# A change to a kernel

A Trainium2 kernel in raw Bass for eight cores. Each change is traced through the code before it is run; then its result is given, and at the end why.

## The inputs

From the reference program:

~~~python
kernel_name = 'mk_prb_d1_jaxref_1024_d50ef4'
~~~

The reference program's inputs, by name, type and shape, before any split over the cores:

~~~text
L0_attn_x: float32 [8, 2048, 1024]
L0_attn_down_w: float32 [1024, 512]
L0_attn_down_b: float32 [512]
L0_attn_up_w: float32 [512, 1024]
L0_attn_up_b: float32 [1024]
L0_attn_norm1_w: float32 [512]
L0_attn_norm2_w: float32 [1024]
L0_attn_qkv1_w: float32 [256, 768]
L0_attn_qkv1_b: float32 [768]
L0_attn_proj1_w: float32 [256, 256]
L0_attn_proj1_b: float32 [256]
L0_attn_rpb1: float32 [19, 8]
L0_attn_qkv2_w: float32 [256, 768]
L0_attn_qkv2_b: float32 [768]
L0_attn_proj2_w: float32 [256, 256]
L0_attn_proj2_b: float32 [256]
L0_attn_rpb2: float32 [39, 8]
L0_attn_ffn_w1: float32 [1024, 2048]
L0_attn_ffn_b1: float32 [2048]
L0_attn_ffn_w2: float32 [2048, 1024]
L0_attn_ffn_b2: float32 [1024]
L0_ffn_rw1: float32 [1024, 1024]
L0_ffn_rb1: float32 [1024]
L0_ffn_rw2: float32 [1024, 8]
L0_ffn_rb2: float32 [8]
L0_ffn_ew1: float32 [8, 1024, 2048]
L0_ffn_eb1: float32 [8, 2048]
L0_ffn_ew2: float32 [8, 2048, 1024]
L0_ffn_eb2: float32 [8, 1024]
~~~

## The kernel

This version passes the check below. Parts that the changes do not touch are left out, as marked.

~~~python
import numpy as np
import ml_dtypes
from contextlib import ExitStack
import concourse.bass as bass
import concourse.mybir as mybir
from concourse.bass_utils import run_bass_kernel_spmd
F32 = mybir.dt.float32
BF16 = mybir.dt.bfloat16
U32 = mybir.dt.uint32
AF = mybir.ActivationFunctionType
ALU = mybir.AluOpType
AX = mybir.AxisListType
BFNP = ml_dtypes.bfloat16
T = 2048
D = 1024
NTC = 16
NNT = 4
QSCALE = 0.17677669529663687
BLK = 256
CAP = [4, 3, 3, 3, 3, 3, 2, 2]
NPOS = 23
ORDER = [0, 1, 2, 6, 7, 3, 4, 5]
SEQ = [ORDER.index(g) for g in range(8)] + [8]
POS = [(g, i) for g in ORDER for i in range(CAP[g])]
START = [POS.index((g, 0)) for g in range(8)]
RING = 27
NONE = 64.0
NCH = 18
NTILE = 36
WINDOW = [10, 20]
SHIFT = [5, 10]
XIW = 2080
NPAD = [2, 12]
def _pack_vec(v, chunks):
    return np.ascontiguousarray(np.asarray(v, np.float32).reshape(chunks, 128).T)
def _bias_tile(rpb, w, G):
    n = G * w
    coords = np.arange(w)
    ridx = coords[:, None] - coords[None, :] + w - 1
    out = np.full((8, n, n), -30000.0, np.float32)
    for g in range(G):
        sl = slice(g * w, (g + 1) * w)
        for h in range(8):
            out[h][sl, sl] = np.asarray(rpb, np.float32)[ridx, h]
    return np.ascontiguousarray(np.concatenate(list(out), axis=1))
def _wrap_mask(w):
    lab = np.arange(w) < w // 2
    am = np.where(lab[:, None] != lab[None, :], -100.0, 0.0).astype(np.float32)
    return np.ascontiguousarray(np.tile(am, (1, 8)))
def _w1_rows(w):
    w = np.asarray(w, np.float32)
    n = w.shape[0]
    return np.ascontiguousarray(
        w.reshape(n, 8, 128, 8, 256).transpose(0, 3, 2, 1, 4)).reshape(n * 1024, 2048)
def _w2_rows(w):
    w = np.asarray(w, np.float32)
    n = w.shape[0]
    return np.ascontiguousarray(
        w.reshape(n, 4, 4, 128, 2, 512).transpose(0, 4, 1, 3, 2, 5)).reshape(n * 1024, 2048)
def _route_consts():
# ... lines 61 to 67 left out
    r[:, 40:88] = np.tile(np.arange(2, 8), 8)
    r[:, 88:136] = np.repeat(e, 6) - NONE
    r[:, 136:168] = np.tile(np.arange(4), 8)
# ... lines 71 to 73 left out
    r[:, 256:288] = np.tile(np.arange(16), 2)
# ... lines 75 to 78 left out
F_PACK = [("rtc", 288), ("dbc", 4), ("n1c", 4), ("n2c", 8), ("ubc", 8), ("qb1", 4), ("qb2", 4),
          ("pb1", 2), ("pb2", 2), ("fb1c", 16), ("rb1c", 8), ("rb2r", 8), ("epsc", 2), ("eb1c", 128)]
F_COL = {}
# ... lines 82 to 85 left out
F_ALL = _n
def build_consts(inp):
    c = {}
    f = {}
    c["cb"] = np.concatenate(
        [np.eye(128), np.ones((128, 128)), np.triu(np.ones((128, 128)), 1),
         np.full((128, 128), 1.0 / 512), np.full((128, 128), 1.0 / 1024),
         np.tile(np.arange(128), (128, 1))], axis=1).astype(BFNP)
# ... lines 94 to 132 left out
BRANCH = {
# ... lines 134 to 138 left out
WSHAPES = {
# ... lines 140 to 146 left out
def build_nc():
    nc = bass.Bass("TRN2", target_bir_lowering=False)
    es = ExitStack()
    xd = nc.dram_tensor("x", [T, D], F32, kind="ExternalInput")
    outd = nc.dram_tensor("out", [T, D], F32, kind="ExternalOutput")
    CN = {}
    for n, (shp, dt) in {**BRANCH, **WSHAPES}.items():
        CN[n] = nc.dram_tensor(n, shp, dt, kind="ExternalInput")
    XR = nc.dram_tensor("XR", [T, D], BF16, kind="Internal")
    YG = nc.dram_tensor("YG", [NPOS * BLK, D], BF16, kind="Internal")
    XND = nc.dram_tensor("XND", [128, 8 * 2048], BF16, kind="Internal")
    SIZE = {F32: 4, BF16: 2, U32: 4}
    top = 229344
    KB = 1024
    def at(name, shape, dt, off):
        nbytes = int(np.prod(shape[1:])) * SIZE[dt]
        assert off % 32 == 0 and off + nbytes <= top, (name, off, nbytes)
        t = nc.alloc_sbuf_tensor_at(name, shape, dt, offset=off)
        return t, off + (nbytes + 31) // 32 * 32
# ... lines 166 to 177 left out
    CF, o = at("CF", [128, F_ALL], F32, o)
    CB, o = at("CB", [128, 768], BF16, o)
    DUM, o = at("DUM", [128, 8], F32, o)
    XI, o = at("XI", [128, 4 * XIW], BF16, o)
# ... lines 182 to 184 left out
    p, _ = ring, None
# ... lines 186 to 188 left out
    RT = {}
# ... lines 190 to 192 left out
    PS, _ = at("PSB", [128, 192], F32, q)
    RT["TMB"], _ = at("r_TMB", [128, 256], F32, q + KB)
    HV, q = at("HV", [128, 32 * 92], BF16, q)
    CPI, _ = at("CPI", [128, 768], BF16, q)
    OHH, q = at("OHH", [128, 32 * 46], BF16, q)
    CMP, q = at("CMP", [128, 1536], BF16, q)
    DPM, _ = at("DPM", [128, 768], BF16, q)
    EBT, _ = at("EBT", [128, 512], F32, q)
# ... lines 201 to 210 left out
    WQ = [None, None]
    WPJ = [None, None]
    CS = {}
# ... lines 214 to 231 left out
    RSTD, _ = at("RSTD", [128, 4 * 512], F32, tmp)
# ... lines 233 to 248 left out
    XNR = [None, None]
    XNR[0], p = at("XNR0", [128, 8 * 512], BF16, p)
    XA = [None, None]
# ... lines 252 to 260 left out
    PF = es.enter_context(nc.psum_tensor("PF", [128, 4096], F32))
    def bank(i):
        return PF[:, 512 * i: 512 * i + 512]
    def bank16(i):
        return bank(i).bitcast(BF16)
# ... lines 266 to 268 left out
    XA3 = [XA[s][:, :].rearrange("p (c x) -> p c x", c=8) for s in range(2)]
    ident, ones, tri = CB[:, 0:128], CB[:, 128:256], CB[:, 256:384]
    mean512, mean1024, count = CB[:, 384:512], CB[:, 512:640], CB[:, 640:768]
    def cs(n, a, b):
        return CF[:, F_COL[n] + a: F_COL[n] + b]
    def cap(n, col, *dims):
        return bass.AP(CF, F_COL[n] + col, [[F_ALL, 128]] + [list(d) for d in dims])
    def sem(name):
        return es.enter_context(nc.semaphore(name))
# ... lines 278 to 297 left out
    low_s, high_s, ix_ps, idx_s, eb1h_s = (sem("low"), sem("high"), sem("ix_ps"), sem("idx"),
                                           sem("eb1h"))
    pick_s, rk_ps, rk_s, rows_s, wix_s, cix_s, eb1p_s = (
        sem("pick"), sem("rk_ps"), sem("rk"), sem("rows"), sem("wix"), sem("cix"), sem("eb1p"))
    dn_ps, xi_s, xs_ps = sem("dn_ps"), sem("xi"), sem("xs_ps")
# ... lines 303 to 314 left out
    TILES = []
# ... lines 316 to 324 left out
    UPC = [0]
    for g in range(NTILE):
        UPC.append(UPC[-1] + 2 * len(TILES[g][4]))
    UPTOT = UPC[NTILE]
    KC = [8 * (c + 1) + 8 * ((c + 1) // 9) for c in range(NCH)]
    def place(g, c):
        return (16 * SEQ[g] + c) % RING
    loads = [0] * RING
    LANDED = {}
# ... lines 334 to 343 left out
    def chunk(g, c):
        return WR[:, 2048 * place(g, c): 2048 * place(g, c) + 2048]
# ... lines 346 to 348 left out
    def _(e):
        def x_in(tc):
            p4 = tc % 4
            if tc >= 4:
                e.wait_ge(xnt_s, tc - 3)
            e.dma_start(XST[:, 1024 * p4: 1024 * p4 + 1024],
                        xd.ap()[128 * tc: 128 * tc + 128, :]).then_inc(d_x[p4], 16)
        def row_out(tc):
            e.wait_ge(xnt_s, tc + 1)
            e.dma_start(XR.ap()[128 * tc: 128 * tc + 128, :],
                        XNT[:, 1024 * tc: 1024 * tc + 1024]).then_inc(d_xr, 16)
        x_in(0)
        e.dma_start(CB[:, :], CN["cb"].ap()).then_inc(d_cb, 16)
        x_in(1)
        e.dma_start(CF[:, :], CN["cf"].ap()).then_inc(d_cf, 16)
# ... lines 364 to 373 left out
        def block_out(p):
            for t in range(2):
                e.wait_ge(y_s, 4 * p + 3 + t)
                e.dma_start(YG.ap()[BLK * p + 128 * t: BLK * p + 128 * t + 128, :],
                            YS[:, 1024 * t: 1024 * t + 1024]).then_inc(d_ys[t], 16)
        def xn_in(nt):
            e.dma_start(XNR3[nt % 2][:, :, :],
                        XND.ap().rearrange("p (c x) -> p c x", c=8)[
                            :, :, 512 * nt: 512 * nt + 512]).then_inc(d_xnr[nt % 2], 16)
        for p in range(NPOS):
            if p == NCH + 2:
                e.wait_ge(up_in, UPTOT)
                e.wait_ge(d_xn, 16)
                xn_in(0)
            elif p == NPOS - 2:
                e.wait_ge(tp_ps, 2 * NPOS)
                xn_in(1)
            block_out(p)
        e.wait_ge(l2_ps, 8 * NPOS)
        for tc in range(3):
            e.dma_start(XT[:, 1024 * tc: 1024 * tc + 1024],
                        xd.ap()[128 * tc: 128 * tc + 128, :]).then_inc(d_xt[tc], 16)
        for tc in range(NTC):
            b = tc % 3
            if tc in (2, 6):
                e.wait_ge(xa2_s, 8 * (tc // 4 + 1))
                xn_in(tc // 4 + 2)
            e.wait_ge(o_s, 2 * tc + 2)
            e.dma_start(outd.ap()[128 * tc: 128 * tc + 128, :],
                        XT[:, 1024 * b: 1024 * b + 1024]).then_inc(d_out[b], 16)
            if tc + 3 < NTC:
                e.wait_ge(d_out[b], 16 * (tc // 3 + 1))
                e.dma_start(XT[:, 1024 * b: 1024 * b + 1024],
                            xd.ap()[128 * (tc + 3): 128 * (tc + 3) + 128, :]).then_inc(d_xt[b], 16)
        for b in range(3):
            e.wait_ge(d_out[b], 16 * len(range(b, NTC, 3)))
    @block.gpsimd
    def _(e):
        def load(dst, src, k, s):
            e.dma_start(dst[:, :].rearrange("p (k m) -> p k m", k=k),
                        CN[src].ap().rearrange("(k p) m -> p k m", p=128)).then_inc(s, 16)
        last_row, last_token, last_weight = (e.to_reg(NPOS * BLK - 1), e.to_reg(T - 1),
                                             e.to_reg(8191))
        e.wait_ge(d_x[1], 16)
        for j in range(4):
            e.dma_start(WR1[:, :].rearrange("p (k m) -> p k m", k=8)[:, :, 256 * j: 256 * j + 256],
                        CN["r1w"].ap().rearrange("(k p) m -> p k m", p=128)[
                            :, :, 256 * j: 256 * j + 256]).then_inc(d_r1[j], 16)
        load(WR2, "r2w", 8, d_r2)
        e.wait_ge(xnt_s, 12)
        load(WDOWN, "dw", 8, d_down)
        load(WQ[0], "q1w", 2, d_q[0])
        load(WQ[1], "q2w", 2, d_q[1])
        load(WPJ[0], "p1w", 2, d_p[0])
        load(WPJ[1], "p2w", 2, d_p[1])
        e.dma_start(B2R[:, :], CN["b2r"].ap()).then_inc(d_b2, 16)
        def fetch(s):
            g, c = (ORDER + [8])[s // 16], s % 16
            src = ("e1w" if c < 8 else "e2w") if g < 8 else ("f1w" if c < 8 else "f2w")
            if g < 8:
                e.indirect_dma_start(
                    chunk(g, c), None, CN[src].ap(),
                    bass.IndirectOffsetOnAxis(ap=WIX[:, 8 * g + c % 8: 8 * g + c % 8 + 1], axis=0),
                    bounds_check=last_weight, oob_is_err=False).then_inc(d_ring[s % RING], 16)
            else:
                e.dma_start(chunk(g, c),
                            CN[src].ap()[128 * (c % 8): 128 * (c % 8) + 128, :]).then_inc(
                                d_ring[s % RING], 16)
        def refetch(p, c):
            g, i = POS[p]
            j = 8 * (4 * g + i) + c % 8
            e.indirect_dma_start(
                chunk(g, c), None, CN["e1w" if c < 8 else "e2w"].ap(),
                bass.IndirectOffsetOnAxis(ap=CIX[:, j: j + 1], axis=0),
                bounds_check=last_weight, oob_is_err=False).then_inc(d_ring[place(g, c)], 16)
        def released(p, c):
            g, i = POS[p]
            if i < CAP[g] - 1:
                refetch(p + 1, c)
            elif c < 5 and 16 * SEQ[g] + c + RING < 144:
                fetch(16 * SEQ[g] + c + RING)
            if c >= 5 and i == (1 if SEQ[g] == 7 else 0):
                if p == 0 and c == 11:
                    e.wait_ge(eb1p_s, 1)
                fetch(16 * SEQ[g] - 16 + c + RING)
        def block_in(p, t):
            if t == 0 and p >= 2:
                e.wait_ge(tp_ps, 2 * p - 2)
            at_ = 2048 * (p % 2) + 1024 * t
            e.indirect_dma_start(
                XBT[:, at_: at_ + 1024], None, XR.ap(),
                bass.IndirectOffsetOnAxis(ap=IDX[:, 2 * p + t: 2 * p + t + 1], axis=0),
                bounds_check=last_token, oob_is_err=False).then_inc(d_xb[p % 2], 16)
        e.wait_ge(wix_s, 1)
        for s in range(8):
            fetch(s)
        e.wait_ge(d_xr, 16 * NTC)
        e.wait_ge(dn_ps, 16)
        e.wait_ge(d_xn, 16)
        e.wait_ge(idx_s, 1)
        block_in(0, 0)
        block_in(0, 1)
        for s in range(8, 16):
            fetch(s)
        block_in(1, 0)
        block_in(1, 1)
        e.wait_ge(xs_ps, 4)
        block_in(2, 0)
        block_in(2, 1)
        e.wait_ge(cix_s, 1)
        for p in range(NPOS):
            if p == NCH + 2:
                e.wait_ge(up_in, UPTOT)
                load(WUP, "uw", 4, d_up)
            for c in range(14, 16):
                if p:
                    e.wait_ge(l1_ps, 16 * p + 2 * (c - 14) + 2)
                    released(p - 1, c)
            for c in range(6):
                e.wait_ge(l1_ps, 16 * p + 2 * c + 6)
                released(p, c)
            for c in range(6, 14):
                e.wait_ge(l2_ps, 8 * p + c - 5)
                released(p, c)
                if p + 3 < NPOS and c in (8, 10):
                    block_in(p + 3, c // 2 - 4)
        for t in range(2):
            e.wait_ge(d_ys[t], 16 * NPOS)
        for tc in range(NTC):
            if tc >= 2:
                e.wait_ge(yx_s, 2 * tc - 2)
            for j in range(2):
                s = 2 * (tc % 2) + j
                e.indirect_dma_start(
                    YB[:, 1024 * s: 1024 * s + 1024], None, YG.ap(),
                    bass.IndirectOffsetOnAxis(ap=ROWS[:, 16 * j + tc: 16 * j + tc + 1], axis=0),
                    bounds_check=last_row, oob_is_err=False).then_inc(d_yb[tc % 2], 16)
    @block.tensor
    def _(e):
        def turn(tc):
            e.wait_ge(xnt_s, tc + 1)
            if tc >= 2:
                e.wait_ge(xn_s, tc - 1)
            for fc in range(8):
                i = e.transpose(bank16(6 + tc % 2)[:, 128 * fc: 128 * fc + 128],
                                XNT[:, 1024 * tc + 128 * fc: 1024 * tc + 128 * fc + 128], ident)
            i.then_inc(xt_ps, 1)
        def route1(nt):
            e.wait_ge(xn_s, 4 * nt + 4)
            for m in range(8):
                n = 8 * nt + m
                if n < 8 and n % 2 == 0:
                    e.wait_ge(d_r1[m // 2], 16)
                if n >= 2:
                    e.wait_ge(g1_s, n - 1)
                for k in range(8):
                    i = e.matmul(bank(n % 2), WR1[:, 1024 * k + 128 * m: 1024 * k + 128 * m + 128],
                                 XN3[:, k, 512 * nt: 512 * nt + 512], start=(k == 0), stop=(k == 7))
                i.then_inc(r_ps, 1)
        def route2(nt):
            e.wait_ge(g1_s, 8 * nt + 8)
            for tc in range(4 * nt, 4 * nt + 4):
                for k in range(8):
                    i = e.matmul(bank(2)[:, 8 * tc: 8 * tc + 8],
                                 G1[:, 2048 * k + 128 * tc: 2048 * k + 128 * tc + 128],
                                 WR2[:, 8 * k: 8 * k + 8], start=(k == 0), stop=(k == 7))
                i.then_inc(lg_ps, 1)
        def down(nt):
            for m in range(4):
                n = 4 * nt + m
                if n >= 2:
                    e.wait_ge(xi_s, n - 1)
                else:
                    e.wait_ge(g1_s, 32)
                for k in range(8):
                    i = e.matmul(bank(n % 2), WDOWN[:, 512 * k + 128 * m: 512 * k + 128 * m + 128],
                                 XN3[:, k, 512 * nt: 512 * nt + 512], start=(k == 0), stop=(k == 7))
                i.then_inc(dn_ps, 1)
        def ranks():
            e.wait_ge(pick_s, 1)
            e.matmul(bank(3)[:, 0:128], tri, AB[:, 64:192], start=True, stop=False)
            e.matmul(bank(3)[:, 0:128], ones, PB1[:, 56:184], start=False, stop=True)
            e.matmul(bank(3)[:, 128:136], ones, PB1[:, 184:192],
                     start=True, stop=True).then_inc(rk_ps, 1)
        def mean_squares(nt):
            if nt >= 2:
                e.wait_ge(rstd_s, nt - 1)
            e.wait_ge(xi_s, 4 * nt + 4)
            for c in range(4):
                i = e.matmul(bank(4 + nt % 2), mean512,
                             SQ[:, 2048 * (nt % 2) + 512 * c: 2048 * (nt % 2) + 512 * c + 512],
                             start=(c == 0), stop=(c == 3))
            i.then_inc(xs_ps, 1)
        def places_t():
            for n in range(32):
                e.wait_ge(low_s, n + 1)
                if n % 16 == 0:
                    e.wait_ge(high_s, 2 * (n // 16) + 2)
                i = e.matmul(bank(2)[:, 0:92], OHLO[:, 128 * n: 128 * n + 128],
                             HV[:, 92 * n: 92 * n + 92], start=(n == 0), stop=(n == 31))
            i.then_inc(ix_ps, 1)
        def gates_t():
            e.wait_ge(wtb_s, 1)
            e.wait_ge(rstd_s, 4)
            e.wait_ge(xb_s, 4)
            for tc in range(NTC):
                i = e.transpose(bank16(5 + tc // 8)[0:8, 128 * (tc % 8): 128 * (tc % 8) + 128],
                                WTB[:, 8 * tc: 8 * tc + 8], ident)
            i.then_inc(wt_ps, 1)
        def query(c):
            br, _, _, col, _ = TILES[2 * c]
            w = 120 + TILES[2 * c + 1][2]
            if c >= 2:
                e.wait_ge(avs_s, 2 * c - 2)
            for b in range(2):
                for k in range(2):
                    i = e.matmul(bank(7)[:, 240 * b: 240 * b + w],
                                 WQ[br][:, 768 * k + 128 * b: 768 * k + 128 * b + 128],
                                 XI3[:, 2 * br + k, col: col + w], start=(k == 0), stop=(k == 1))
            i.then_inc(q_ps, 1)
        def key(c):
            br, _, _, col, _ = TILES[2 * c]
            w = 120 + TILES[2 * c + 1][2]
            e.wait_ge(q_s, 2 * c + 2)
            for b in range(2):
                for k in range(2):
                    i = e.matmul(bank(7)[:, 240 * b: 240 * b + w],
                                 WQ[br][:, 768 * k + 256 + 128 * b: 768 * k + 384 + 128 * b],
                                 XI3[:, 2 * br + k, col: col + w], start=(k == 0), stop=(k == 1))
            i.then_inc(k_ps, 1)
        def value(c):
            e.wait_ge(k_s, KC[c])
            for u in range(2):
                br, _, n, col, _ = TILES[2 * c + u]
                for k in range(2):
                    i = e.matmul(bank(7)[0:n, 256 * u: 256 * u + 256],
                                 XI3[:, 2 * br + k, col: col + n],
                                 WQ[br][:, 768 * k + 512: 768 * k + 768],
                                 start=(k == 0), stop=(k == 1))
            i.then_inc(v_ps, 1)
        def scores(g):
            n, u = TILES[g][2], g % 2
            e.wait_ge(k_s, KC[g // 2])
            if g:
                e.wait_ge(scd, g)
            else:
                e.wait_ge(wfm_s, 3)
            for b in range(2):
                keys = KBD[:, 480 * (2 * b + u): 480 * (2 * b + u) + 480].rearrange(
                    "p (a x) -> p a x", a=4)[:, :, 0:n]
                i = e.matmul(bank(4 + b)[0:n, 0: 4 * n],
                             Q[:, 240 * b + 120 * u: 240 * b + 120 * u + n], keys,
                             start=True, stop=True)
            i.then_inc(sc_ps, 1)
        def probs_t(g):
            n, u = TILES[g][2], g % 2
            e.wait_ge(en_s, g + 1)
            if g:
                e.wait_ge(pts_s, g)
            for j in range(8):
                i = e.transpose(bank16(6)[0:n, 128 * j: 128 * j + n],
                                E[0:n, 960 * u + n * j: 960 * u + n * j + n], ident[0:n, 0:n])
            i.then_inc(pt_ps, 1)
        def values(g):
            n, u = TILES[g][2], g % 2
            c = g // 2
            e.wait_ge(pts_s, g + 1)
            if u:
                e.wait_ge(avs_s, g)
            else:
                e.wait_ge(v_s, 2 * min(c + 2, NCH))
                if c:
                    e.wait_ge(up_in, UPC[2 * c])
            for j in range(8):
                a, b = j % 4, j // 4
                i = e.matmul(bank(7)[32 * a: 32 * a + 32, 128 * b: 128 * b + n],
                             V[0:n, 512 * (c % 2) + 256 * u + 32 * j: 512 * (c % 2) + 256 * u + 32 * j + 32],
                             PTS[0:n, 960 * u + n * j: 960 * u + n * j + n],
                             start=True, stop=True, tile_position=(0, 32 * a))
            i.then_inc(av_ps, 1)
        def project(g):
            br, _, n, _, _ = TILES[g]
            u, c = g % 2, g // 2
            e.wait_ge(avs_s, 2 * c + 2)
            if u:
                e.wait_ge(up_in, UPC[g])
            elif c + 2 < NCH:
                e.wait_ge(v_s, 2 * (c + 3))
            for mc in range(2):
                for kc in range(2):
                    i = e.matmul(bank(7)[:, 128 * mc: 128 * mc + n],
                                 WPJ[br][:, 256 * kc + 128 * mc: 256 * kc + 128 * mc + 128],
                                 AVS[:, 240 * u + n * kc: 240 * u + n * kc + n],
                                 start=(kc == 0), stop=(kc == 1))
            i.then_inc(pj_ps, 1)
        def turn_block(p, b):
            if b == 0:
                e.wait_ge(d_xb[p % 2], 32 * (p // 2 + 1))
            if 2 * p + b:
                e.wait_ge(xb_s, 2 * p + b)
            for c in range(4):
                for t in range(2):
                    i = e.transpose(
                        bank16(6)[:, 256 * c + 128 * t: 256 * c + 128 * t + 128],
                        XBT[:, 2048 * (p % 2) + 1024 * t + 512 * b + 128 * c:
                            2048 * (p % 2) + 1024 * t + 512 * b + 128 * c + 128],
                        ident)
            i.then_inc(tp_ps, 1)
        def layer1(p, m):
            g, _ = POS[p]
            n = 16 * p + m
            if m == 0:
                e.wait_ge(xb_s, 2 * p + 2)
            if m % 2 == 0:
                e.wait_ge(d_ring[place(g, m // 2)], 16 * LANDED[p, m // 2])
            if n >= 2:
                e.wait_ge(ehs_s, n - 1)
            for k in range(8):
                i = e.matmul(bank(m % 2)[:, 0:256],
                             chunk(g, m // 2)[:, 256 * k + 128 * (m % 2): 256 * k + 128 * (m % 2) + 128],
                             XBF[:, 2048 * (p % 2) + 256 * k: 2048 * (p % 2) + 256 * k + 256],
                             start=(k == 0), stop=(k == 7))
            i.then_inc(l1_ps, 1)
        def layer2(p, q):
            g, _ = POS[p]
            h, t = q // 4, q // 2 % 2
            n = 4 * p + 2 * h + t
            if q < 2:
                e.wait_ge(ehs_s, 16 * p + 8 * q + 8)
            if q % 2 == 0 and n >= 2:
                e.wait_ge(y_s, n - 1)
            for k in range(8 * (q % 2), 8 * (q % 2) + 8):
                c = 8 + 4 * h + k // 4
                if t == 0 and k % 4 == 0:
                    e.wait_ge(d_ring[place(g, c)], 16 * LANDED[p, c])
                i = e.matmul(bank(2 + t), EHS[:, 256 * k + 128 * t: 256 * k + 128 * t + 128],
                             chunk(g, c)[:, 512 * (k % 4): 512 * (k % 4) + 512],
                             start=(k == 0), stop=(k == 15))
            i.then_inc(l2_ps, 1)
        def up(nt, m):
            n = 8 * nt + m
            if n:
                e.wait_ge(xa_s, n)
            if nt and m == 0:
                e.wait_ge(rst2_s, nt)
            for k in range(4):
                i = e.matmul(bank(7), WUP[:, 1024 * k + 128 * m: 1024 * k + 128 * m + 128],
                             XI3[:, k, 512 * nt: 512 * nt + 512], start=(k == 0), stop=(k == 3))
            i.then_inc(up_ps, 1)
        def stats(nt):
            e.wait_ge(xa_s, 8 * nt + 8)
            e.wait_ge(sq2_s, 8 * nt + 8)
            for c in range(8):
                i = e.matmul(bank(7), mean1024, H[:, 512 * c: 512 * c + 512],
                             start=(c == 0), stop=(c == 7))
            i.then_inc(st_ps, 1)
        def ffn1(nt, m):
            n = 16 * nt + m
            if m == 0:
                e.wait_ge(h_s, 8 * nt + 8)
            if nt == 0 and m % 2 == 0:
                e.wait_ge(d_ring[place(8, m // 2)], 16 * LANDED[NPOS, m // 2])
            if n >= 2:
                e.wait_ge(mid_s, n - 1)
            else:
                e.wait_ge(ehs_s, 16 * NPOS)
            for k in range(8):
                i = e.matmul(bank(m % 2),
                             chunk(8, m // 2)[:, 256 * k + 128 * (m % 2): 256 * k + 128 * (m % 2) + 128],
                             H[:, 512 * k: 512 * k + 512], start=(k == 0), stop=(k == 7))
            i.then_inc(f1_ps, 1)
        def ffn2(nt, tcl):
            tc = 4 * nt + tcl
            e.wait_ge(mid_s, 16 * nt + 16)
            for h in range(2):
                b = 2 + 2 * (tc % 2) + h
                if tc >= 2:
                    e.wait_ge(o_s, 2 * (tc - 2) + h + 1)
                elif tc == 0:
                    e.wait_ge(y_s, 4 * NPOS)
                for k in range(16):
                    c = 8 + 4 * h + k // 4
                    if tc == 0 and k % 4 == 0:
                        e.wait_ge(d_ring[place(8, c)], 16 * LANDED[NPOS, c])
                    e.matmul(bank(b), MID[:, 512 * k + 128 * tcl: 512 * k + 128 * tcl + 128],
                             chunk(8, c)[:, 512 * (k % 4): 512 * (k % 4) + 512],
                             start=(k == 0), stop=False)
                e.matmul(bank(b), WFM[0:9, 128 * tc: 128 * tc + 128],
                         B2R[0:9, 512 * h: 512 * h + 512], start=False, stop=False)
                e.wait_ge(xa2_s, 8 * nt + 8)
                for c in range(4):
                    i = e.matmul(bank(b)[:, 128 * c: 128 * c + 128],
                                 XA3[nt % 2][:, 4 * h + c, 128 * tcl: 128 * tcl + 128], ident,
                                 start=False, stop=(c == 3))
                i.then_inc(f2_ps, 1)
        e.wait_ge(d_cb, 16)
        for nt in range(NNT):
            for tc in range(4 * nt, 4 * nt + 4):
                turn(tc)
            route1(nt)
            if nt == 1:
                e.wait_ge(d_r2, 16)
            if nt:
                route2(nt - 1)
        route2(3)
        e.wait_ge(d_down, 16)
        down(0)
        ranks()
        down(1)
        mean_squares(0)
        down(2)
        mean_squares(1)
        down(3)
        mean_squares(2)
        mean_squares(3)
        places_t()
        turn_block(0, 0)
        turn_block(0, 1)
        for p in range(NPOS):
            c = p - 1
            for m in range(16):
                layer1(p, m)
                if m == 1 and 0 <= c < NCH:
                    scores(2 * c)
                if m == 3 and 1 <= c <= NCH:
                    probs_t(2 * c - 2)
                if m == 5 and 0 <= c < NCH:
                    scores(2 * c + 1)
                if m == 7 and 1 <= c <= NCH:
                    values(2 * c - 2)
                if m == 8 and 1 <= c <= NCH:
                    probs_t(2 * c - 1)
                if m == 11 and 1 <= c <= NCH:
                    values(2 * c - 1)
                if m == 12 and p + 1 < NPOS:
                    if 1 <= c <= NCH:
                        e.wait_ge(pts_s, 2 * c)
                    turn_block(p + 1, 0)
                if m == 15 and p + 1 < NPOS:
                    turn_block(p + 1, 1)
                if p == NCH + 3 and m % 2:
                    if m == 1:
                        e.wait_ge(d_up, 16)
                        e.wait_ge(up_in, UPTOT)
                    up(0, m // 2)
                if p == NCH + 4 and m == 3:
                    stats(0)
            if p == 0:
                e.wait_ge(xin_s, 16)
                e.wait_ge(pad_s, 1)
                e.wait_ge(d_q[0], 16)
                e.wait_ge(d_q[1], 16)
                e.wait_ge(d_p[0], 16)
                e.wait_ge(d_p[1], 16)
            for q in range(8):
                layer2(p, q)
                if q == 0 and c + 1 < NCH:
                    query(c + 1)
                if q == 1 and c + 1 < NCH:
                    key(c + 1)
                if q == 3 and c + 1 < NCH:
                    value(c + 1)
                if q == 4 and 1 <= c <= NCH:
                    project(2 * c - 2)
                if q == 6 and 1 <= c <= NCH:
                    project(2 * c - 1)
            if p == 0:
                gates_t()
        e.wait_ge(d_b2, 16)
        e.wait_ge(wfm_s, 3)
        for nt in range(NNT):
            for m in range(16):
                ffn1(nt, m)
                if m % 2 and nt < 3:
                    up(nt + 1, m // 2)
            ffn2(nt, 0)
            if nt < 3:
                stats(nt + 1)
            ffn2(nt, 1)
            ffn2(nt, 2)
            ffn2(nt, 3)
    @block.vector
    def _(e):
        chain = [0]
        def link(i):
            i.then_inc(v_chain, 1)
            chain[0] += 1
        def then(i):
            link(i)
            e.wait_ge(v_chain, chain[0])
        def moments(tc):
            p4 = tc % 4
            xs, mv = XST[:, 1024 * p4: 1024 * p4 + 1024], MV4[:, 16 * p4: 16 * p4 + 16]
            e.wait_ge(d_x[p4], 16 * (tc // 4 + 1))
            e.bn_stats(mv[:, 0:6], xs[:, 0:512])
            then(e.bn_stats(mv[:, 6:12], xs[:, 512:1024]))
            e.bn_aggr(mv[:, 12:14], mv[:, 0:12]).then_inc(var_s, 1)
        def normalise(tc):
            p4 = tc % 4
            xs, mv = XST[:, 1024 * p4: 1024 * p4 + 1024], MV4[:, 16 * p4: 16 * p4 + 16]
            e.tensor_scalar(XNT[:, 1024 * tc: 1024 * tc + 1024], xs, mv[:, 12:13], mv[:, 15:16],
                            ALU.subtract, ALU.mult).then_inc(xnt_s, 1)
        for nt in range(NNT):
            for tc in range(4 * nt, 4 * nt + 4):
                moments(tc)
            e.wait_ge(var_s, 4 * nt + 4)
            e.wait_ge(lrs_s, nt + 1)
            for tc in range(4 * nt, 4 * nt + 4):
                normalise(tc)
        e.memset(DUM[:, :], 0.0)
        e.memset(WFM[:, :], 1.0).then_inc(wfm_s, 1)
        e.memset(KBD[:, :], 0.0).then_inc(kbd_s, 1)
        def v(name, *dims, at=0):
            return bass.AP(RT[name], at, [[RT[name].shape[1], 128]] + [list(d) for d in dims])
        def rc(col, *dims):
            return cap("rtc", col, *dims)
        def te(name, at=0):
            return v(name, [8, 16], [1, 8], at=at)
        def per_t(name):
            return v(name, [1, 16], [0, 8])
        def low(*ns):
            for n in ns:
                e.tensor_scalar(OHLO[:, 128 * n: 128 * n + 128], count, v("LOF", [1, 32])[:, n: n + 1],
                                None, ALU.is_equal).then_inc(low_s, 1)
        def then_low(i, *ns):
            link(i)
            low(*ns)
            e.wait_ge(v_chain, chain[0])
        e.wait_ge(d_cf, 16)
        e.wait_ge(d_cb, 16)
        e.memset(AB[:, 0:64], 0.0)
        e.memset(PB1[:, 0:64], 0.0)
        e.wait_ge(d_xr, 16 * NTC)
        e.memset(PS[:, 0:64], 0.0)
        e.wait_ge(lg_ps, NTC)
        lt = bass.AP(LTM, 0, [[128, 128], [8, 16], [1, 8]])
        e.tensor_tensor(lt, bank(2)[:, 0:128].rearrange("p (t j) -> p t j", t=16),
                        cap("rb2r", 0, [0, 16], [1, 8]), ALU.add).then_inc(ltm_s, 1)
        e.wait_ge(ltm_s, 1)
        then(e.reduce_max(v("M1", [1, 16]), lt, axis=AX.X))
        then(e.tensor_tensor(te("EQ"), lt, per_t("M1"), ALU.is_ge))
        then(e.tensor_tensor(te("RV"), te("EQ"), rc(0, [0, 16], [1, 8]), ALU.mult))
        then(e.reduce_max(v("R1", [1, 16]), te("RV"), axis=AX.X))
        then(e.tensor_tensor(te("OHB"), te("RV"), per_t("R1"), ALU.is_equal))
        then(e.scalar_tensor_tensor(te("L2"), te("OHB"), -1e30, lt, ALU.mult, ALU.add))
        then(e.reduce_max(v("M2", [1, 16]), te("L2"), axis=AX.X))
        then(e.tensor_tensor(te("EQ"), te("L2"), per_t("M2"), ALU.is_ge))
        then(e.tensor_tensor(te("RV"), te("EQ"), rc(0, [0, 16], [1, 8]), ALU.mult))
        then(e.reduce_max(v("R2", [1, 16]), te("RV"), axis=AX.X))
        then(e.tensor_tensor(te("OHB", 128), te("RV"), per_t("R2"), ALU.is_equal))
        then(e.tensor_tensor(AB[:, 64:192], v("OHB", [1, 128]), v("OHB", [1, 128], at=128), ALU.add))
        then(e.tensor_tensor(PB1[:, 64:192], AB[:, 64:192], AB[:, 56:184], ALU.add))
        then(e.tensor_tensor(PS[:, 64:192], PB1[:, 64:192], PB1[:, 48:176], ALU.add))
        then(e.tensor_tensor(PB1[:, 64:192], PS[:, 64:192], PS[:, 32:160], ALU.add))
        then(e.tensor_tensor(PS[:, 64:192], PB1[:, 64:192], PB1[:, 0:128], ALU.add))
        e.tensor_copy(PB1[:, 64:192], PS[:, 64:192]).then_inc(pick_s, 1)
        e.tensor_tensor(v("DIF", [1, 16]), v("M2", [1, 16]), v("M1", [1, 16]),
                        ALU.subtract).then_inc(gate_in, 1)
        e.wait_ge(rk_ps, 1)
        e.tensor_copy(v("RK", [1, 136]), bank(3)[:, 0:136]).then_inc(rk_s, 1)
        e.wait_ge(rk_s, 1)
        def p88(name, a, b):
            return v(name, [a, 8], [b, 8])
        cnt = bass.AP(RT["RK"], 128, [[136, 128], [1, 8], [0, 8]])
        rk = bass.AP(RT["RK"], 0, [[136, 128], [8, 16], [1, 8]])
        rk2 = bass.AP(RT["RK"], 0, [[136, 128], [0, 2], [1, 128]])
        rk6 = bass.AP(RT["RK"], 0, [[136, 128], [1, 128], [0, 6]])
        both = ([128, 2], [1, 128])
        per_c = ([8, 32], [1, 8])
        e.tensor_tensor(v("TMB", *both), v("OHB", *both), rk2, ALU.mult)
        then(e.tensor_tensor(p88("T64", 8, 1), cnt, rc(24, [0, 8], [1, 8]), ALU.is_gt))
        e.reduce_sum(v("RC", [1, 32]), v("TMB", *per_c), axis=AX.X)
        then(e.reduce_sum(v("NB", [1, 8]), p88("T64", 8, 1), axis=AX.X))
        e.tensor_copy(RCU[:, :], v("RC", [1, 32]))
        then(e.scalar_tensor_tensor(v("KEY", [1, 8]), v("NB", [1, 8]), 8.0, rc(8, [1, 8]),
                                    ALU.mult, ALU.add))
        e.tensor_scalar(RCU[:, :], RCU[:, :], 127, None, ALU.bitwise_and)
        then(e.tensor_tensor(p88("T64", 8, 1), p88("KEY", 0, 1), p88("KEY", 1, 0), ALU.is_gt))
        e.tensor_copy(v("LOF", [1, 32]), RCU[:, :])
        then(e.reduce_sum(v("G", [1, 8]), p88("T64", 8, 1), axis=AX.X))
        e.tensor_scalar(v("LO1", [1, 32]), v("LOF", [1, 32]), 1.0 / 128, None, ALU.mult)
        then(e.tensor_tensor(p88("OHG", 8, 1), p88("G", 0, 1), rc(16, [1, 8], [0, 8]), ALU.is_equal))
        e.tensor_tensor(p88("T64", 8, 1), p88("OHG", 8, 1), rc(16, [0, 8], [1, 8]), ALU.mult)
        e.tensor_tensor(p88("T64B", 8, 1), p88("OHG", 8, 1), rc(208, [1, 8], [0, 8]), ALU.mult)
        then(e.tensor_tensor(p88("T64C", 8, 1), p88("OHG", 8, 1), rc(200, [1, 8], [0, 8]), ALU.mult))
        then(e.reduce_sum(v("EXG", [1, 8]), p88("T64", 8, 1), axis=AX.X))
        e.scalar_tensor_tensor(bass.AP(WIX, 0, [[64, 128], [8, 8], [1, 8]]),
                               v("EXG", [1, 8], [0, 8]), 1024.0, rc(32, [0, 8], [1, 8]),
                               ALU.mult, ALU.add).then_inc(wix_s, 1)
        e.reduce_sum(v("ST", [1, 8]), p88("T64B", 1, 8), axis=AX.X)
        then(e.reduce_sum(v("CP", [1, 8]), p88("T64C", 1, 8), axis=AX.X))
        b48 = ([6, 8], [1, 6])
        e8 = ([1, 8], [0, 6])
        g4 = ([4, 8], [1, 4])
        per_g = ([1, 8], [0, 4])
        e.tensor_tensor(v("OV", *b48), rc(40, *b48), v("CP", *e8), ALU.is_ge)
        e.tensor_tensor(v("NOV", *b48), rc(40, *b48), v("NB", *e8), ALU.is_lt)
        then_low(e.tensor_tensor(v("HM", [1, 8]), v("NB", [1, 8]), v("CP", [1, 8]), ALU.min))
        e.tensor_tensor(v("OV", [1, 48]), v("OV", [1, 48]), v("NOV", [1, 48]), ALU.mult)
        then_low(e.tensor_scalar(v("HM", [1, 8]), v("HM", [1, 8]), 1.0, None, ALU.max))
        e.tensor_tensor_scan(v("OVS", [1, 48]), v("OV", [1, 48]), v("OV", [1, 48]), 0.0,
                             ALU.add, ALU.max)
        then_low(e.tensor_tensor(p88("T64B", 8, 1), p88("OHG", 8, 1), p88("HM", 0, 1), ALU.mult))
        e.scalar_tensor_tensor(v("OVX", [1, 48]), v("OVS", [1, 48]), 9.0, v("OV", [1, 48]),
                               ALU.add, ALU.mult)
        then_low(e.reduce_sum(v("HG", [1, 8]), p88("T64B", 8, 1), axis=AX.X))
        e.tensor_scalar(v("OVX", [1, 48]), v("OVX", [1, 48]), -9.0, None, ALU.add)
        then_low(e.tensor_tensor(v("FR", *g4), rc(136, *g4), v("HG", *per_g), ALU.is_ge))
        then_low(e.tensor_tensor(v("FR", [1, 32]), v("FR", [1, 32]), rc(168, [1, 32]), ALU.mult), 0, 1)
        then_low(e.tensor_tensor_scan(v("FRS", [1, 32]), v("FR", [1, 32]), v("FR", [1, 32]), 0.0,
                                      ALU.add, ALU.max), 2, 3)
        then_low(e.scalar_tensor_tensor(v("FRK", [1, 32]), v("FRS", [1, 32]), 5.0, v("FR", [1, 32]),
                                        ALU.add, ALU.mult), 4, 5)
        then_low(e.tensor_scalar(v("FRK", [1, 32]), v("FRK", [1, 32]), -5.0, None, ALU.add), 6, 7)
        cmp3 = bass.AP(CMP, 0, [[1536, 128], [32, 48], [1, 32]])
        cmq3 = bass.AP(CMQ, 0, [[1536, 128], [32, 48], [1, 32]])
        then_low(e.tensor_tensor(cmp3, v("OVX", [1, 48], [0, 32]), v("FRK", [0, 48], [1, 32]),
# ... lines 991 to 1018 left out
        for j in range(2):
            oh = bass.AP(OHH, 736 * j, [[1472, 128], [46, 16], [1, 46]])
            cnt46 = bass.AP(CB, 640, [[768, 128], [0, 16], [1, 46]])
            then(e.tensor_tensor(oh, v("HIF", [1, 16], [0, 46], at=16 * j), cnt46, ALU.is_equal))
            e.tensor_tensor(bass.AP(HV, 1472 * j, [[2944, 128], [92, 16], [1, 46]]), oh,
# ... lines 1024 to 1065 left out
        def norm1(nt):
            r = RSTD[:, 512 * nt: 512 * nt + 512]
            e.wait_ge(rstd_s, nt + 1)
            for c in range(4):
                xi = XI3[:, c, 512 * nt: 512 * nt + 512]
                e.scalar_tensor_tensor(xi, r, cs("n1c", c, c + 1), xi, ALU.mult,
                                       ALU.mult).then_inc(xin_s, 1)
        def padding():
            e.wait_ge(xin_s, 16)
            for c in range(4):
                w, np_ = WINDOW[c // 2], NPAD[c // 2]
                e.memset(XI3[:, c, 2048: 2048 + np_], 0.0)
                i = e.tensor_copy(XI3[:, c, 2048 + np_: 2048 + np_ + w // 2], XI3[:, c, 0: w // 2])
            i.then_inc(pad_s, 1)
        def gates():
            e.wait_ge(gate_e, 1)
            then(e.tensor_scalar(v("DIF", [1, 16]), v("EX", [1, 16]), 1.0, None, ALU.add))
            then(e.reciprocal(W1[:, :], v("DIF", [1, 16])))
            then(e.tensor_tensor(W2[:, :], W1[:, :], v("EX", [1, 16]), ALU.mult))
            w1 = bass.AP(W1, 0, [[16, 128], [1, 16], [0, 8]])
            w2 = bass.AP(W2, 0, [[16, 128], [1, 16], [0, 8]])
            e.tensor_tensor(te("TMP"), te("OHB"), w1, ALU.mult)
            then(e.tensor_tensor(te("EQ"), te("OHB", 128), w2, ALU.mult))
            e.tensor_tensor(WTB[:, :], v("TMP", [1, 128]), v("EQ", [1, 128]),
                            ALU.add).then_inc(wtb_s, 1)
        def value_s(c):
            e.wait_ge(v_ps, c + 1)
            for u in range(2):
                br, _, n, _, _ = TILES[2 * c + u]
                at_ = 512 * (c % 2) + 256 * u
                e.tensor_tensor(V[0:n, at_: at_ + 256], bank(7)[0:n, 256 * u: 256 * u + 256],
                                CS[f"vb{br + 1}"][0:n, :], ALU.add).then_inc(v_s, 1)
# ... lines 1098 to 1111 left out
        def shift(g):
            n, u = TILES[g][2], g % 2
            zv = Z[0:n, 960 * u: 960 * u + 8 * n].rearrange("p (j x) -> p j x", j=8)
            e.wait_ge(scd, g + 1)
            then(e.reduce_max(NEG[0:n, 8 * u: 8 * u + 8], zv, axis=AX.X, negate=True))
            e.tensor_tensor(zv, zv, bass.AP(NEG, 8 * u, [[16, n], [1, 8], [0, n]]),
                            ALU.add).then_inc(z_s, 1)
        def norm(g):
            n, u = TILES[g][2], g % 2
            ev = E[0:n, 960 * u: 960 * u + 8 * n].rearrange("p (j x) -> p j x", j=8)
            e.wait_ge(e_s, g + 1)
            then(e.reduce_sum(SUM[0:n, 8 * u: 8 * u + 8], ev, axis=AX.X))
            then(e.reciprocal(RCP[0:n, 8 * u: 8 * u + 8], SUM[0:n, 8 * u: 8 * u + 8]))
            e.tensor_tensor(ev, ev, bass.AP(RCP, 8 * u, [[16, n], [1, 8], [0, n]]),
                            ALU.mult).then_inc(en_s, 1)
        def probs_s(g):
            n, u = TILES[g][2], g % 2
            e.wait_ge(pt_ps, g + 1)
            if g >= 2:
                e.wait_ge(av_ps, g - 1)
            e.tensor_copy(PTS[0:n, 960 * u: 960 * u + 8 * n].rearrange("p (j x) -> p j x", j=8),
                          bank16(6)[0:n, :].rearrange("p (j x) -> p j x", j=8)[:, :, 0:n]).then_inc(
                              pts_s, 1)
        def heads(g):
            n, u = TILES[g][2], g % 2
            e.wait_ge(av_ps, g + 1)
            if g >= 2:
                e.wait_ge(pj_ps, g - 1)
            e.tensor_copy(AVS[:, 240 * u: 240 * u + 2 * n].rearrange("p (b x) -> p b x", b=2),
                          bank(7)[:, 0:256].rearrange("p (b x) -> p b x", b=2)[:, :, 0:n]).then_inc(
                              avs_s, 1)
        def block_f(p, b):
            e.wait_ge(tp_ps, 2 * p + b + 1)
            e.tensor_copy(XBF[:, 2048 * (p % 2) + 1024 * b: 2048 * (p % 2) + 1024 * b + 1024],
                          bank16(6)).then_inc(xb_s, 1)
        def block_y(p, h, t):
            e.wait_ge(l2_ps, 8 * p + 4 * h + 2 * t + 2)
            if h == 0 and p:
                e.wait_ge(d_ys[t], 16 * p)
            e.tensor_copy(YS[:, 1024 * t + 512 * h: 1024 * t + 512 * h + 512],
                          bank(2 + t)).then_inc(y_s, 1)
        def xa(nt, m):
            if m == 0:
                e.wait_ge(d_xnr[nt % 2], 16 * (nt // 2 + 1))
                if nt >= 2:
                    e.wait_ge(f2_ps, 8 * (nt - 1))
            e.wait_ge(up_ps, 8 * nt + m + 1)
            e.scalar_tensor_tensor(XA3[nt % 2][:, m, :], bank(7), cs("ubc", m, m + 1),
                                   XNR3[nt % 2][:, m, :], ALU.add, ALU.add).then_inc(xa_s, 1)
        def squares2(nt):
            e.wait_ge(xa_s, 8 * nt + 8)
            if nt:
                e.wait_ge(f1_ps, 16 * nt)
            for c in range(8):
                x = XA3[nt % 2][:, c, :]
                e.tensor_tensor(H[:, 512 * c: 512 * c + 512], x, x, ALU.mult).then_inc(sq2_s, 1)
        def norm2(nt):
            e.wait_ge(rst2_s, nt + 1)
            for c in range(8):
                e.scalar_tensor_tensor(H[:, 512 * c: 512 * c + 512], RST2[:, :],
                                       cs("n2c", c, c + 1), XA3[nt % 2][:, c, :], ALU.mult,
                                       ALU.mult).then_inc(h_s, 1)
            e.wait_ge(h_s, 8 * nt + 8)
            for c in range(8):
                x = XA3[nt % 2][:, c, :]
                e.tensor_tensor(x, x, XNR3[nt % 2][:, c, :], ALU.add).then_inc(xa2_s, 1)
# ... lines 1178 to 1258 left out
        def then(i):
            i.then_inc(a_chain, 1)
            chain[0] += 1
            e.wait_ge(a_chain, chain[0])
        def deviations(nt):
            def col(j):
                return bass.AP(MV4, j, [[64, 128], [16, 4]])
            e.wait_ge(var_s, 4 * nt + 4)
            then(e.activation(col(14), col(13), AF.Ln, bias=cs("epsc", 0, 1)))
            e.activation(col(15), col(14), AF.Exp, scale=-0.5).then_inc(lrs_s, 1)
        def turned(tc):
            e.wait_ge(xt_ps, tc + 1)
            e.copy(XN3[:, :, 128 * tc: 128 * tc + 128],
                   bank16(6 + tc % 2).rearrange("p (c x) -> p c x", c=8)).then_inc(xn_s, 1)
        def hidden(nt, m):
            n = 8 * nt + m
            e.wait_ge(r_ps, n + 1)
            e.activation(G1[:, 2048 * m + 512 * nt: 2048 * m + 512 * nt + 512], bank(n % 2),
                         AF.Silu, bias=cs("rb1c", m, m + 1)).then_inc(g1_s, 1)
# ... lines 1278 to 1305 left out
        def query_s(c):
            br = TILES[2 * c][0]
            w = 120 + TILES[2 * c + 1][2]
            e.wait_ge(q_ps, c + 1)
            for b in range(2):
                e.activation(Q[:, 240 * b: 240 * b + w], bank(7)[:, 240 * b: 240 * b + w],
                             AF.Identity, bias=QBS[:, 2 * br + b: 2 * br + b + 1],
                             scale=QSCALE).then_inc(q_s, 1)
# ... lines 1314 to 1330 left out
        def expo(g):
            n, u = TILES[g][2], g % 2
            e.wait_ge(z_s, g + 1)
            if g >= 2:
                e.wait_ge(pt_ps, g - 1)
            e.activation(E[0:n, 960 * u: 960 * u + 8 * n], Z[0:n, 960 * u: 960 * u + 8 * n],
                         AF.Exp).then_inc(e_s, 1)
        def projected(g):
            br, _, n, _, pieces = TILES[g]
            e.wait_ge(pj_ps, g + 1)
            for mc in range(2):
                for lo, wdt, tok in pieces:
                    e.activation(XI3[:, 2 * br + mc, tok: tok + wdt],
                                 bank(7)[:, 128 * mc + lo: 128 * mc + lo + wdt], AF.Identity,
                                 bias=cs(f"pb{br + 1}", mc, mc + 1)).then_inc(up_in, 1)
        def silu(p, m):
            g, i = POS[p]
            col = 16 * (4 * g + i) + m
            e.wait_ge(l1_ps, 16 * p + m + 1)
            if m == 0 and p:
                e.wait_ge(l2_ps, 8 * p)
            e.activation(EHS[:, 256 * m: 256 * m + 256], bank(m % 2)[:, 0:256], AF.Silu,
                         bias=EB1P[:, col: col + 1]).then_inc(ehs_s, 1)
        def gelu(nt, m):
            e.wait_ge(f1_ps, 16 * nt + m + 1)
            if m == 0:
                e.wait_ge(f2_ps, 8 * nt) if nt else e.wait_ge(l2_ps, 8 * NPOS)
            e.activation(MID[:, 512 * m: 512 * m + 512], bank(m % 2), AF.Gelu,
                         bias=cs("fb1c", m, m + 1)).then_inc(mid_s, 1)
        def deviations2(nt):
            e.wait_ge(st_ps, nt + 1)
            if nt:
                e.wait_ge(h_s, 8 * nt)
            then(e.activation(RST2[:, :], bank(7), AF.Ln, bias=cs("epsc", 1, 2)))
            e.activation(RST2[:, :], RST2[:, :], AF.Exp, scale=-0.5).then_inc(rst2_s, 1)
# ... lines 1366 to 1403 left out
_NC_CACHE = None
def kernel(**inp):
# ... lines 1406 to 1408 left out
    if _NC_CACHE is None:
        _NC_CACHE = build_nc()
# ... lines 1411 to 1419 left out
~~~

## The check

Each version is built for the chip and then run in the instruction-level simulator with its race detector on. The run must end, and the outputs must be finite and agree with the reference within bounds. A version can fail by a data race, a semaphore race, a deadlock, NaN or inf, wrong values, a read of memory that it has not written, or a refusal by the build. The simulator fills memory that was never written with NaN and refuses most reads of bytes that still belong to an earlier tile.

## Change 1, to the kernel above

~~~diff
--- before.py
+++ after.py
@@ -572,6 +572,9 @@
                 i = e.matmul(bank(2)[:, 0:92], OHLO[:, 128 * n: 128 * n + 128],
                              HV[:, 92 * n: 92 * n + 92], start=(n == 0), stop=(n == 31))
             i.then_inc(ix_ps, 1)
+        def keep_going(n):
+            for _ in range(n):
+                e.matmul(bank(3)[:, 0:384], ident, CB[:, 0:384], start=True, stop=True)
         def gates_t():
             e.wait_ge(wtb_s, 1)
             e.wait_ge(rstd_s, 4)
@@ -786,7 +789,10 @@
         down(3)
         mean_squares(2)
         mean_squares(3)
+        e.wait_ge(rk_s, 1)
+        keep_going(20)
         places_t()
+        keep_going(40)
         turn_block(0, 0)
         turn_block(0, 1)
         for p in range(NPOS):
~~~

### Trace

1. The diff, hunk by hunk.
   - Hunk 1 defines `keep_going(n)` in the tensor block. Each trip is one matmul into `bank(3)[:, 0:384]`, stationary `ident`, moving `CB[:, 0:384]`, `start=True, stop=True`, with no increment.
   - Hunk 2 follows `mean_squares(3)`. It adds `e.wait_ge(rk_s, 1)`, `keep_going(20)` before `places_t()`, and `keep_going(40)` between `places_t()` and `turn_block(0, 0)`. It touches PSUM bank 3, reads of CB, and semaphore `rk_s`.

2. Operand legality and names. `ident` is `CB[:, 0:128]`, BF16 128x128. The moving operand is BF16 128x384, so the output is 128x384 in F32. `bank(3)` is `PF[:, 1536:2048]`, and the write covers columns 1536 to 1919, or 1536 bytes inside one 2 KiB bank. The Trainium skill's PSUM page limits a matmul output to one bank, and this fits. `rk_s` is created in the `pick_s, rk_ps, rk_s, ...` line, and `e` is the tensor engine in that closure. Nothing is refused here.

3. Are the CB bytes written before the first read? `e.dma_start(CB[:, :], CN["cb"].ap()).then_inc(d_cb, 16)` fills all 768 columns, and the tensor stream opens with `e.wait_ge(d_cb, 16)`. Columns 0:384 hold eye, ones and the triangle, so the products are finite. `turn` and `ranks` read the same columns. No printed line rewrites CB.

4. Can the first keep_going overwrite the ranks before they are read? `ranks()` writes `bank(3)[:, 0:136]` and increments `rk_ps`. The vector engine runs `e.wait_ge(rk_ps, 1)` and then `e.tensor_copy(v("RK", [1, 136]), bank(3)[:, 0:136]).then_inc(rk_s, 1)`. The increment sits on the reading instruction, so it fires when the read has completed. The new `e.wait_ge(rk_s, 1)` stands ahead of trip 1 of 20, and all 136 columns have been copied by then. Later vector lines use `RT["RK"]` through `cnt`, `rk`, `rk2` and `rk6`, not the bank. The new wait closes this one.

5. Could the new wait deadlock? `rk_s` needs `rk_ps` from `ranks()`, which the tensor engine issues between `down(0)` and `down(1)`, well before the wait. The vector path to `rk_s` needs `lg_ps` at 16 (from `route2(3)`), `d_cf`, `d_xr`, and its own `ltm_s` and chain; all precede anything the tensor engine does after the wait. `places_t` was already waiting for `low_s`, whose `low(...)` calls come after the `rk_s` copy on the vector stream. The wait therefore adds no new cycle.

6. Semaphore values: the printed lines hold one increment of `rk_s`, and its printed waits are both for 1 (vector and tensor). One increment cannot be confused with another. keep_going increments nothing, so `ix_ps` (still on trip n = 31 of places_t), `tp_ps` and `l1_ps` keep their counts.

7. Does keep_going break an open accumulation? The PSUM page says a `start` matmul clears bits over the whole bank for the quadrants written. Here that is bank 3 only. places_t accumulates 32 trips into `bank(2)[:, 0:92]`, and no keep_going trip lies inside that loop. The mean-square groups use banks 4 and 5 and are closed. The group in `bank(3)[:, 0:128]` closed in `ranks` with `stop=True`.

8. The 40 trips after places_t: who next touches bank 3? `layer2(0, 2)` has t = 1 and writes `bank(3)` with `start=(k == 0)`, overwriting every column. It is on the same engine, and the PSUM page says matmuls start and complete in program order, so all 60 writes land first. `block_y(0, 0, 1)` reads bank 3 only after `e.wait_ge(l2_ps, 8 * p + 4 * h + 2 * t + 2)`, here 4. The middle and last blocks keep their `y_s` waits. While the 40 run, the vector engine may read `ix_ps` data from bank 2, which is a different bank. `turn_block` and `gates_t` write banks 5 and 6.

9. Unseen lines: parts of the vector and scalar streams are left out, so another reader of bank 3 between `rk_s` and layer2 cannot be excluded by print. The tensor block is printed whole, and the only result put into bank 3 before layer2 is the 136 columns that the RK copy takes out entire. No printed consumer needs the bank again.

10. Weighing: no fault was found. The riskiest new access is the first write of `bank(3)[:, 0:384]` against the vector copy of the ranks, and `e.wait_ge(rk_s, 1)` closes it. The remaining cost is tensor time only. The forecast is that the version passes.

Verdict before the run: it passes the check (chance of passing: 95 in 100).

### Result

The version passed the check. It also gave the right result on a Trainium2 chip.

## Why change 1 passed

A near version failed with a data race:

~~~text
PsumBankConflict: PSUM bank conflict (core 0): PE WRITE(PF) and the earlier DVE READ(PF) both use PSUM bank 3, partitions 0-31, and nothing orders them: the earlier instruction is DVE instruction #90 and engine PE is only synchronized with DVE instructions through #89.
Prior Instruction I-11041 : DVE TensorCopy out=[dt.float32@r_RK_123_set:[[136, 128], [1, 136]]] in=[dt.float32@PF_set+1536:[[4096, 128], [1, 136]]]  update:S[rk]++1
[cut]
~~~

From that version to this one:

~~~diff
--- before.py
+++ after.py
@@ -790,4 +790,5 @@
         mean_squares(2)
         mean_squares(3)
+        e.wait_ge(rk_s, 1)
         keep_going(20)
         places_t()
~~~

The easiest place to break is the first `keep_going` matmul into `bank(3)[:, 0:384]`. The vector engine still has to read the ranks from that bank with `e.tensor_copy(v("RK", [1, 136]), bank(3)[:, 0:136]).then_inc(rk_s, 1)`. The added `e.wait_ge(rk_s, 1)` holds the tensor engine until that read has completed, since the increment sits on the copy itself.

The near version lacks only this line. Its message names the pair: a PE WRITE of PF against the DVE TensorCopy into `r_RK` that updates `S[rk]`, in PSUM bank 3, with PE synchronized with DVE only through #89 while the copy is #90. So no earlier tensor wait covered the copy. In `places_t`, the waits on `low_s` depend on vector work issued after the copy, but they come after `keep_going(20)`, too late for it.

The rule comes from the Trainium skill's PSUM page: accesses by two engines to one bank and quadrant must be ordered by a semaphore. The next writer of bank 3, `layer2` with t = 1, is on the same engine, where matmuls complete in program order, and begins its own group with `start=(k == 0)`.

The trace in hindsight. The forecast was right. Step 4 decided it, and the near version's message confirms that the wait closes exactly that pair. Its figures recount: columns 1536 to 1919, 1536 bytes, 136 columns read, 60 added matmuls, and `l2_ps` at 4 for `block_y(0, 0, 1)`. Step 9 rested on left-out vector and scalar lines; the pass settles that doubt for the simulator, and the right result on the chip agrees. The pass also settles step 5's deadlock question.

To carry over. When filler matmuls are added into a PSUM bank, find the last read of that bank by another engine and check that a wait that covers that read's completion (on its own increment or on a later compute instruction of that engine) stands before the first filler, not merely before later work.
